# A change to a kernel

A Trainium2 kernel in Tile. Each change is traced through the code before it is run; then its result is given, and at the end why.

## The kernel

This version passes the check below. Parts that the changes do not touch are left out, as marked.

~~~python
from contextlib import ExitStack
import concourse.bass as bass
import concourse.tile as tile
from concourse import bass_isa, mybir
from concourse._compat import with_exitstack
F32 = mybir.dt.float32
AF = mybir.ActivationFunctionType
ALU = mybir.AluOpType
AX = mybir.AxisListType
PSUM = bass.MemoryType.PSUM
DRAM = bass.MemoryType.DRAM
P = 128
# ... lines 13 to 20 left out
def make_identity(nc, pool, out):
    Q = 32
    col, row, same = (pool.tile([P, Q], F32, name=f"id_{k}") for k in ("col", "row", "same"))
# ... lines 24 to 79 left out
        first, last = images(0, B - LAST), images(B - LAST, B)
# ... lines 81 to 146 left out
    T = P // HB
# ... lines 148 to 401 left out
def landmarks(nc, tc, acc, gamma, beta, wqkv, mask, ident, qm, km, pinvT, early):
    B, M = qm.shape[1], qm.shape[3]
    H = mask.shape[1]
    NP = H // 2
# ... lines 406 to 412 left out
    with ExitStack() as ctx:
# ... lines 414 to 416 left out
        def bank():
            return ps.tile([P, GI, M], F32, tag="bank", name="lm_bank")
        def wide(n):
            return [ps.tile([P, W, n], F32, tag="bank", name="lm_bank") for _ in range(2)]
        def tiles(name, n=NT):
# ... lines 422 to 427 left out
        PT = tiles("pt", len(FLIP))
# ... lines 429 to 433 left out
        def project_queries(w):
            q = bank()
# ... lines 436 to 438 left out
        def project_keys(w):
            k = bank()
# ... lines 441 to 445 left out
        def similarities(w):
            s = [bank() for n in range(NP)]
# ... lines 448 to 483 left out
        def squares(k):
            sides = range(2 if k in FLIP else 1)
            ps_ = [bank() for i in sides]
# ... lines 487 to 489 left out
        def fill(k):
            idle_products(nc, bank().rearrange("p i m -> p (i m)"), ident, wqkv, *[3 * P] * k)
        with tc.manual_schedule(
            engines={mybir.EngineType.PE, mybir.EngineType.DVE, mybir.EngineType.Activation, mybir.EngineType.Pool}
        ):
            fill(5)
            for w in range(B // GI):
                p = ps.tile([P, W, P], F32, tag="bank", name="lm_bank")
# ... lines 498 to 537 left out
            def run(*ops):
                blocks = []
                for op, k, it, across in ops:
# ... lines 541 to 544 left out
                    else:
                        out = bank()
# ... lines 547 to 566 left out
            F = list(FLIP)
# ... lines 568 to 572 left out
            def both(k, it):
                return flipped("T", k, it) + straight("PZ", k, it)
            fill(6)
            for it in range(ITERS):
# ... lines 577 to 579 left out
                if it:
                    slots[0] = flipped("E", F[2], old) + slots[0]
                    for place, k in ((9, 2), (7, 1), (4, 0)):
                        slots.insert(place, both(F[k], old))
# ... lines 584 to 599 left out
def conv_lines(nc, pool, conv_w, dram):
    H, _, KS, _ = conv_w.shape
    T = 32
    W = T + KS - 1
    flat = dram.tile([H, T + W], F32, name="cb_flat")
    line = pool.tile([H, T + W], F32, name="cb_line")
# ... lines 606 to 623 left out
def attention_tiles(nc, cp, sp, ps, dram, late, shape, values, conv_w, w_out, b_out, ffn_w, ident):
    N, F = shape
    H = conv_w.shape[0]
    M = P // 2
    DH = F // H
    C = 4
    NP = H // 2
    W2 = 2 * DH
    BF = mybir.dt.bfloat16
# ... lines 633 to 635 left out
    for h in range(H):
        r = PLACE[h] * W2 + h % 2 * DH
        nc.scalar.dma_start(out=wo[r : r + DH], in_=w_out[h * DH : (h + 1) * DH])
    B = values.shape[0]
    none = sp.tile([DH, F], F32, name="at_none")
    nc.vector.memset(none, 0.0)
    for first in (0, DH + N):
        late.append((
            values[:, first : first + DH, :].rearrange("b r f -> r b f"), none[:, None, :].to_broadcast([DH, B, F])
# ... lines 645 to 652 left out
    ones_b = cp.tile([P, P], BF, name="at_onesb")
# ... lines 654 to 657 left out
    for k in range(2):
        a = cp.tile([P, NP, W2, C], BF, name=f"at_top{k}")
        nc.vector.memset(a, 0.0)
        tops.append(a)
        a = cp.tile([P, NP, 2, DH], F32, name=f"at_g{k}")
# ... lines 663 to 672 left out
    minus = cp.tile([P, 2, M], BF, name="at_minus")
    ident_b = cp.tile([P, P], BF, name="at_identb")
# ... lines 675 to 682 left out
def load_rows(nc, pool, t1, b, g):
    F, GC = P, 4 * P
    a = pool.tile([P, GC // P, F], F32, tag="xh", name="at_xh", bufs=3)
    nc.sync.dma_start(out=a, in_=t1[b, g * GC : (g + 1) * GC, F + 4 :].rearrange("(k p) f -> p k f", p=P))
    return a
def attention(nc, tc, t1, gamma, beta, wqkv, ident, mhalf, fixed, xp, rows, qm, km, pinvT, vd, t2, wx, wx_stats, out, ahead):
    B, N, _ = t1.shape
    F = P
    M = km.shape[3]
    H = fixed[0].shape[1] * 2
    DH = F // H
    K = N // P
    C = 4
    Q = K // C
    NP = H // 2
    W2 = 2 * DH
    GC = C * P
    BF = mybir.dt.bfloat16
    with ExitStack() as ctx:
# ... lines 702 to 704 left out
        wk = ctx.enter_context(tc.tile_pool(name="at_wk", bufs=1, reuse_waits="tile"))
        sm = ctx.enter_context(tc.tile_pool(name="at_sm", bufs=2, reuse_waits="tile"))
        ps = ctx.enter_context(tc.tile_pool(name="at_ps", bufs=1, space=PSUM, reuse_waits="tile"))
        def bank(k, shape, dtype=F32):
            return ps.tile(shape, dtype, tag=f"bank{k}", name=f"at_bank{k}")
        def banks(*ks):
            return [bank(k, [P, GC]) for k in ks]
# ... lines 712 to 729 left out
                gr = Group()
                gr.im, gr.g = im, g
                gr.cols = slice(g * GC, (g + 1) * GC)
                im.groups.append(gr)
            return im
        def projected(im):
            im.qm = qm[:, im.b].rearrange("p j m -> p (j m)")
            im.mxq = sm.tile([P, NP, Q], F32, tag="mxq", name="at_mxq")
        def attended(im):
            im.km = km[:, im.b].rearrange("p j m -> p (j m)")
            im.PB = wk.tile([P, NP, M], F32, tag="pb", name="at_pb")
            nc.sync.dma_start(out=im.PB.rearrange("p n m -> p (n m)"), in_=pinvT[im.b])
        def load(gr):
            gr.xh = load_rows(nc, xp, t1, gr.im.b, gr.g)
        def load_sum(gr):
            gr.T = wk.tile([P, C, F + 4], F32, tag="T", name="at_T", bufs=4)
            nc.sync.dma_start(out=gr.T, in_=t1[gr.im.b, gr.cols, 0 : F + 4].rearrange("(k p) f -> p k f", p=P))
        def load_values(gr):
            gr.win = wk.tile([P, NB, F // 2], F32, tag="win", name="at_win", bufs=3)
            rows = vd[gr.im.b]
            for r in range(2):
                nc.sync.dma_start(
                    out=gr.win[half(r)],
                    in_=bass.AP(
                        tensor=rows.tensor, offset=rows.offset + gr.g * GC * F + r * (F // 2),
                        ap=[[F, W], [W2 * F, NB], [1, F // 2]],
                    ),
                )
        def carry_factors(gr):
            gr.nbt = nb = sm.tile([P, 2, C], F32, tag="nb", name="at_nb")
            nc.gpsimd.tensor_tensor(nb[:, 1], gr.T[:, :, F], gr.T[:, :, F + 2], ALU.mult)
            nc.gpsimd.tensor_scalar(nb[:, 0], gr.T[:, :, F + 2], 1.0, None, ALU.add)
        def carry(gr, c, eng):
            x, scale, bias = gr.T[:, c, 0:F], gr.nbt[:, 0, c : c + 1], gr.nbt[:, 1, c : c + 1]
            if eng is nc.scalar:
                nc.scalar.activation(x, x, AF.Identity, bias=bias, scale=scale)
            else:
                eng.tensor_scalar(x, x, scale, bias, ALU.mult, ALU.add)
        def carry_bias(gr):
            x = gr.T[:, :, 0:F]
            nc.gpsimd.tensor_tensor(x, x, bo[:, None, :].to_broadcast([P, C, F]), ALU.add)
        def turn(a, k):
            p = bank(k, [P, C, P])
            for c in range(C):
                nc.tensor.transpose(p[:, c, :], a[:, c, :], ident)
            return p.rearrange("p c n -> p (c n)")
        def turn_rows(gr, k=4):
            gr.px = turn(gr.xh, k)
        def keep_rows(gr):
            gr.xT = wk.tile([P, GC], F32, tag="xT", name="at_xT", bufs=2)
            nc.scalar.activation(gr.xT, gr.px, AF.Identity, bias=beta, scale=gamma)
        def turn_output(gr, k=1):
            gr.pz = turn(gr.z, k)
        def keep_output(gr):
            gr.zT = wk.tile([P, GC], F32, tag="zT", name="at_zT")
            nc.scalar.copy(gr.zT, gr.pz)
        def project_keys(gr, p=None):
            gr.pk = banks(0)[0] if p is None else p
            nc.tensor.matmul(gr.pk, wqkv[:, P : 2 * P], gr.xT, start=True, stop=True)
        def keep_keys(gr):
            gr.KT = kv.tile([P, GC], F32, tag="KT", name="at_KT")
            nc.scalar.copy(gr.KT, gr.pk)
        def project_values(gr, p=None):
            gr.pv = banks(1)[0] if p is None else p
            for c in range(C):
                cs = slice(c * P, (c + 1) * P)
                nc.tensor.matmul(gr.pv[:, cs], gr.xT[:, cs], wqkv[:, 2 * P : 3 * P], start=True, stop=True)
        def keep_projected(gr):
            gr.V = kv.tile([P, C, F], F32, tag="V", name="at_v")
            nc.scalar.copy(gr.V.rearrange("p c f -> p (c f)"), gr.pv)
            rows = vd[gr.im.b, DH + gr.g * GC : DH + (gr.g + 1) * GC, :]
            nc.sync.dma_start(out=rows.rearrange("(k p) f -> p k f", p=P), in_=gr.V)
        def project_queries(gr):
            (gr.pq,) = banks(5)
            nc.tensor.matmul(gr.pq, wqkv[:, 0:P], gr.xT, start=True, stop=True)
        def keep_queries(gr):
            gr.QT = big.tile([P, GC], F32, tag="QT", name="at_QT", bufs=2 * Q + 1)
            nc.scalar.mul(gr.QT, gr.pq, 0.25)
        def turn_split(im):
            r = bank(3, [P, P])
# ... lines 810 to 817 stand in the diff
            im.G = gs[im.b % 2]
            nc.scalar.copy(im.G[:, :, 0, :], g)
        def greatest(gr):
            gr.s = banks(0, 1, 2, 3)
            for n in range(NP):
                nc.tensor.matmul(gr.s[n], gr.im.qm[quarter(n)], gr.KT[quarter(n)], start=True, stop=True)
        def keep_greatest(gr, order=(3, 2, 1, 0)):
            for n in order:
                nc.vector.tensor_reduce(gr.im.mxq[:, n : n + 1, gr.g], gr.s[n], AX.X, ALU.max)
        def shift(im):
            mx = sm.tile([P, NP], F32, tag="mx", name="at_mx")
            nc.vector.tensor_reduce(mx, im.mxq, AX.X, ALU.max)
            part = sm.tile([P, NP], BF, tag="part", name="at_part")
            nc.gpsimd.tensor_scalar(part, mx, -1.0, None, ALU.mult)
            nc.gpsimd.tensor_copy(split[:, :, 0], part)
            nc.gpsimd.tensor_tensor(mx, mx, split[:, :, 0], ALU.add)
            part = sm.tile([P, NP], BF, tag="part", name="at_part")
            nc.gpsimd.tensor_scalar(part, mx, -1.0, None, ALU.mult)
            nc.gpsimd.tensor_copy(split[:, :, 1], part)
            nc.gpsimd.tensor_tensor(mx, mx, split[:, :, 1], ALU.add)
            nc.gpsimd.tensor_scalar(split[:, :, 2], mx, -1.0, None, ALU.mult)
# ... lines 839 to 860 stand in the diff
                nc.scalar.activation(gr.e[:, n].rearrange("p c m -> p (c m)"), gr.s[n], AF.Exp)
        def attend_values(gr, k=5):
            p = bank(k, [P, P])
            for c in range(C):
                for n in range(NP):
                    nc.tensor.matmul(
                        p[quarter(n)], gr.V[:, c, quarter(n)], gr.e[:, n, c, :],
                        start=(c == 0), stop=(c == C - 1), skip_group_check=True,
                    )
            gr.p = p
        def keep_values(gr):
            im, p = gr.im, gr.p
            if gr.g == 0:
                nc.vector.tensor_copy(im.sums, p)
            else:
                nc.vector.tensor_tensor(im.sums, p, im.sums, ALU.add)
        def add_weights(gr, cs, start=False, eng=nc.gpsimd):
            e, total = gr.e, gr.im.total
            if start:
                eng.tensor_tensor(total, e[:, :, cs[0], :], e[:, :, cs[1], :], ALU.add)
                cs = cs[2:]
            for c in cs:
                eng.tensor_tensor(total, total, e[:, :, c, :], ALU.add)
        def convolve(gr, p):
            at = p.rearrange("p k x -> p (k x)")[:, GC // 2 : GC // 2 * 3].rearrange("p (j x) -> p j x", j=2)
            for h in range(H):
                r, i = divmod(h, H // 2)
                nc.tensor.matmul(
                    at[quarter(PLACE[h]), h % 2], bands[half(r), i, :], gr.win[half(r), :, i * DH : (i + 1) * DH],
                    start=True, stop=True, skip_group_check=True,
                )
            gr.cv = at.rearrange("p j (k d) -> p j k d", d=DH)
        def gather(im):
            at = bank(2, [P, C, P])
            nc.tensor.transpose(at[:, 0, :], im.sums, ident)
            for n in range(NP):
                nc.tensor.matmul(at[:, 1, W2 * n : W2 * n + 2], im.total[:, n, :], ones[:, 0:2], start=True, stop=True)
            im.AV = sm.tile([P, NP, DH], F32, tag="av", name="at_av")
            rs = sm.tile([P, NP], F32, tag="rs", name="at_rs")
            nc.vector.reciprocal(rs, at[:, 1, :].rearrange("p (n c) -> p n c", n=NP)[:, :, 0])
            for j in range(2):
                rows = half(j)
                nc.vector.tensor_tensor(
                    im.AV[rows], at[rows, 0, :].rearrange("p (n j d) -> p n j d", n=NP, j=2)[:, :, j, :],
                    rs[rows, :, None].to_broadcast([M, NP, DH]), ALU.mult,
                )
        def compare(gr):
            gr.both = pair()
            gr.s = (*banks(4, 5), gr.both[:, 0], gr.both[:, 1])
            for c in range(C):
                for n in range(NP):
                    nc.tensor.matmul(
                        gr.s[n][:, c * P : (c + 1) * P], gr.QT[quarter(n), c * P : (c + 1) * P],
                        gr.im.km[quarter(n)], start=True, stop=True,
                    )
        def topmost(gr):
            gr.mx = sm.tile([P, NP, C, 2], F32, tag="cmx", name="at_cmx")
            for s, n, k in ((gr.s[1], 1, 1), (gr.both.rearrange("p n x -> p (n x)"), 2, 2), (gr.s[0], 0, 1)):
                nc.vector.tensor_reduce(
                    gr.mx[:, n : n + k].rearrange("p n c j -> p (n c j)"), s.rearrange("p (x m) -> p x m", m=M), AX.X, ALU.max
                )
        def part_top(gr):
            gr.top = top = tops[gr.g % 2]
            mx = gr.mx.rearrange("p n c j -> p n j c")
            nc.gpsimd.tensor_copy(top[:, :, 0:2], mx)
# ... lines 926 to 933 stand in the diff
            gr.tT = wk.tile([P, GC], BF, tag="topT", name="at_topT")
            nc.scalar.copy(gr.tT, gr.pt.rearrange("p c n -> p (c n)"))
        def soften(gr):
            gr.s = banks(0, 1, 2, 3)
            m2 = minus.rearrange("p j m -> p (j m)")
            for n in range(NP):
                nc.tensor.matmul(gr.s[n], m2[quarter(n)], gr.tT[quarter(n)], start=True, stop=False)
            for n in range(NP):
                nc.tensor.matmul(gr.s[n], gr.im.km[quarter(n)], gr.QT[quarter(n)], start=False, stop=True)
        def softened(gr):
            gr.eT = wk.tile([P, NP, GC], F32, tag="eT", name="at_eT")
            for n in range(NP):
                nc.scalar.activation(gr.eT[:, n], gr.s[n], AF.Exp)
        def attend(gr):
            gr.o = banks(4, 5)
            for h in range(H):
                n, j = divmod(h, 2)
                nc.tensor.matmul(
                    gr.o[j][quarter(PLACE[h])], gr.im.G[half(j), n].rearrange("p t d -> p (t d)"), gr.eT[half(j), n, :],
                    start=True, stop=True,
                )
        def divide(gr, k=2):
            t = wk.tile([P, 2, NB, 2, DH], F32, tag="t", name="at_t")
            for j in range(2):
                nc.vector.transpose(t[:, j].rearrange("p k t d -> p (k t d)"), gr.o[j])
            r = bank(k, [P, 2, NB])
            nc.vector.reciprocal(r, t[:, :, :, 1, 0])
            gr.m = wk.tile([P, NB, 2, DH], F32, tag="m", name="at_m")
            nc.vector.tensor_tensor(
                gr.m.rearrange("p k j d -> p j k d"), t[:, :, :, 0, :], r[:, :, :, None].to_broadcast([P, 2, NB, DH]), ALU.mult
            )
        def add_convolved(gr):
            m = gr.m.rearrange("p k j d -> p j k d")
            nc.vector.tensor_tensor(m, gr.cv, m, ALU.add)
        def turn_attended(gr):
            gr.oT = wk.tile([P, GC], F32, tag="oT", name="at_oT")
            nc.vector.transpose(gr.oT, gr.m.rearrange("p k j d -> p (k j d)"))
        def output(gr, k=3):
            gr.po = bank(k, [P, C, F])
            for c in range(C):
                nc.tensor.matmul(gr.po[:, c, :], gr.oT[:, c * P : (c + 1) * P], wo, start=True, stop=True)
        def keep_sum(gr):
            gr.u = wk.tile([P, C, F], F32, tag="u", name="at_u", bufs=2)
            nc.vector.tensor_tensor(gr.u, gr.po, gr.T[:, :, 0:F], ALU.add)
            for a in (t2, out):
                nc.sync.dma_start(out=a[gr.im.b, gr.cols, :].rearrange("(k p) f -> p k f", p=P), in_=gr.u)
        def measure(gr, cs=range(C)):
            if 0 in cs:
                gr.mu = sm.tile([P, C, 2], F32, tag="mu", name="at_mu")
            for c in cs:
                st = sm.tile([P, 6], F32, tag="st", name="at_st")
                nc.vector.bn_stats(st, gr.u[:, c, :])
                nc.vector.bn_aggr(gr.mu[:, c, :], st)
        def factors(gr):
            gr.r3 = r3 = sm.tile([P, C], F32, tag="r3", name="at_r3")
            inv_std(nc, sm, r3, gr.mu[:, :, 1], mhalf, "at3")
            gr.nb = nb = sm.tile([P, C], F32, tag="nb3", name="at_nb3")
            nc.gpsimd.tensor_tensor(nb, gr.mu[:, :, 0], r3, ALU.mult)
            nc.gpsimd.tensor_scalar(nb, nb, -1.0, None, ALU.mult)
        def normalise(gr):
            gr.z = wk.tile([P, C, F], F32, tag="z", name="at_z")
            for c in range(C):
                nc.scalar.activation(
                    gr.z[:, c, :], gr.u[:, c, :], AF.Identity, bias=gr.nb[:, c : c + 1], scale=gr.r3[:, c : c + 1]
                )
        def feed(gr, k=3):
            (gr.pf,) = banks(k)
            nc.tensor.matmul(gr.pf, wfT, gr.zT, start=True, stop=True)
        def keep_feed(gr):
            gr.fx = fx = wk.tile([P, GC], F32, tag="fx", name="at_fx")
            nc.scalar.copy(fx.rearrange("p (l c) -> p c l", l=STEPS), gr.pf.rearrange("p (c l) -> p c l", l=STEPS))
            nc.sync.dma_start(out=wx[gr.im.b, :, :, gr.g, :], in_=fx.rearrange("p (h x) -> p h x", h=2))
        def measure_feed(gr):
            nc.vector.bn_stats(wx_stats[:, gr.im.b * Q + gr.g, :], gr.fx)
        images = {b: prepare(b) for b in range(B)}
        def group(s):
            b, g = divmod(s, Q)
            return images[b].groups[g] if b in images else None
        def fetch(s):
            b, q = divmod(s, Q)
            if q == Q // 2 and b - 1 in images:
                attended(images[b - 1])
            if q == Q - 1 and b + 1 in images:
                projected(images[b + 1])
            if far := group(s + 3):
                load(far)
            if far := group(s + 2 - 2 * Q):
                load_sum(far)
                load_values(far)
        def first_step(s):
            new, after = group(s), group(s + 1)
            both = pair()
            project_keys(new, both[:, 0])
            project_values(new, both[:, 1])
            keep_keys(new)
            turn_rows(after, 4)
            keep_projected(new)
            project_queries(new)
            keep_rows(after)
            keep_queries(new)
            greatest(new)
            keep_greatest(new, range(NP))
            if s == Q - 1:
                shift(new.im)
            fetch(s)
        def second_step(s):
            new, after, mid, was = group(s), group(s + 1), group(s - Q), group(s - Q - 1)
            project_keys(new)
            if not was:
                sums(mid.im)
            project_values(new)
            if was:
                attend_values(was, 3)
            keep_keys(new)
            keep_projected(new)
            if was:
                keep_values(was)
            turn_rows(after)
            keep_rows(after)
            project_queries(new)
# ... lines 1054 to 1060 stand in the diff
            add_weights(mid, (3, 1, 0, 2), mid.g == 0)
            fetch(s)
        def last_step(s):
            b, q = divmod(s, Q)
            mid, was = group(s - Q), group(s - Q - 1)
            first, cur, third, fourth, fifth = (group(s - 2 * Q + d) for d in (1, 0, -1, -2, -3))
            start = q == 0
            if s == (B + 1) * Q:
                kvs.close()
            if not cur:
                idle_products(nc, banks(5)[0], ident, wqkv, 384, 384)
                if fourth:
                    normalise(fourth)
            if first:
                compare(first)
            if cur:
                softened(cur)
            if start and mid:
                measure_feed(group(s - 2 * Q - 4))
                normalise(fifth)
                turn_output(fifth)
                keep_output(fifth)
                sums(mid.im)
                measure(fourth)
                factors(fourth)
                turn_split(mid.im)
            if first:
                topmost(first)
                carry_factors(first)
                carry(first, 2, nc.gpsimd)
            if start and was:
                gather(was.im)
            if first:
                part_top(first)
                carry(first, 3, nc.gpsimd)
            if third:
                output(third, 0)
                keep_sum(third)
                measure(third, (0, 1))
            if not cur:
                idle_products(nc, banks(5)[0], ident, wqkv, 384, 384)
            if fifth:
                feed(fifth, 1)
# ... lines 1104 to 1110 stand in the diff
            if cur and fourth:
                normalise(fourth)
            if cur:
                attend(cur)
            if mid:
                add_weights(mid, (3, 1, 0), mid.g == 0)
            if cur:
                convolve(cur, pair())
                divide(cur, 3)
            if first:
                turn_top(first)
                keep_top(first)
            if cur:
                add_convolved(cur)
            if mid:
                attend_values(mid)
                keep_values(mid)
            if fourth:
                turn_output(fourth, 4)
                keep_output(fourth)
            if first:
                carry(first, 0, nc.scalar)
                carry(first, 1, nc.scalar)
                soften(first)
            if cur:
                turn_attended(cur)
            if third:
                measure(third, (2, 3))
                factors(third)
            if first:
                carry_bias(first)
            if fifth:
                measure_feed(fifth)
            if mid:
                add_weights(mid, (2,), eng=nc.vector)
            fetch(s)
            ahead(s - B * Q)
        def step(s):
            b, q = divmod(s, Q)
            new, after, mid, was = group(s), group(s + 1), group(s - Q), group(s - Q - 1)
            first, cur, third, fourth, fifth, sixth = (group(s - 2 * Q + d) for d in (1, 0, -1, -2, -3, -4))
            start = q == 0
            if first:
                compare(first)
            if cur:
                softened(cur)
            project_keys(new)
            if start:
                sums(mid.im)
            project_values(new)
            if s == 2 * Q - 1:
                attend_values(was, 3)
                keep_values(was)
            if first:
                topmost(first)
            if sixth:
                measure_feed(sixth)
            if fourth:
                measure(fourth, (0,))
            keep_keys(new)
            keep_projected(new)
            project_queries(new)
            if start and was:
                gather(was.im)
            if fourth:
                measure(fourth, (1,))
            keep_queries(new)
            if start:
# ... lines 1179 to 1201 stand in the diff
            if third:
                keep_sum(third)
            if fourth:
                measure(fourth, (2, 3))
            if cur:
                attend(cur)
            if first:
                keep_top(first)
            add_weights(mid, (3, 1, 0), mid.g == 0)
            if fourth:
                factors(fourth)
            add_weights(mid, (2,))
            if q == Q - 1:
                shift(new.im)
            if cur:
                convolve(cur, pair())
                divide(cur)
            if fifth:
                feed(fifth)
            if after:
                turn_rows(after)
            if fifth:
                keep_feed(fifth)
            if after:
                keep_rows(after)
            if first:
                carry(first, 0, nc.scalar)
            attend_values(mid)
            if cur:
                add_convolved(cur)
            keep_values(mid)
            if first:
                soften(first)
                carry(first, 1, nc.scalar)
                carry_bias(first)
            if cur:
                turn_attended(cur)
            fetch(s)
        with tc.manual_schedule(
            engines={mybir.EngineType.PE, mybir.EngineType.DVE, mybir.EngineType.Activation, mybir.EngineType.Pool}
        ):
            projected(images[0])
            for g, a in enumerate(rows):
                group(g).xh = a
            turn_rows(group(0), 4)
            keep_rows(group(0))
            for s in range(Q * (B + 2) + 3):
                (first_step if s < Q else second_step if s < 2 * Q - 1 else step if s < Q * B else last_step)(s)
def half_image(nc, wx, w, b, h, i, k):
    g = slice(k * 4, (k + 1) * 4)
    nc.sync.dma_start(
        out=w[:, i, g].rearrange("p g l c -> p (g l c)"), in_=wx[b, :, h, g, :].rearrange("p g x -> p (g x)")
    )
def recurrence(nc, tc, wx, wx_stats, t2, v, gamma, beta, ident, mhalf, out, early, filler):
    B, H = wx.shape[:2]
    N = t2.shape[1]
    L = STEPS
    CH = N // L
    C = 16
    G = CH // C
    S = 4
    NB = L // S
    GI = 2
    LANES = 4
    WARM = 12
    AGREE = 2.0 ** -18
    NG = B // GI
    ALL = WARM + L
    APART = 5
    with ExitStack() as ctx:
        cp = ctx.enter_context(tc.tile_pool(name="rc_c", bufs=1))
        vT = cp.tile([P, P], F32, name="rc_vT")
        scale = cp.tile([P, 1], F32, name="rc_scale")
        shift = cp.tile([P, 1], F32, name="rc_shift")
        res = cp.tile([P, NG], F32, name="rc_res")
        with ExitStack() as fast:
            wp = fast.enter_context(tc.tile_pool(name="rc_wp", bufs=1))
            yp_ = fast.enter_context(tc.tile_pool(name="rc_yp", bufs=1))
            tp = fast.enter_context(tc.tile_pool(name="rc_tp", bufs=10))
            ps_z = fast.enter_context(tc.tile_pool(name="rc_psz", bufs=4, space=PSUM))
# ... lines 1282 to 1390 left out
def in_order(nc, tc, wx, t2, vT, scale, shift, ident, out):
    B, H = wx.shape[:2]
# ... lines 1393 to 1490 left out
        with tc.tile_pool(name="first", bufs=1) as first:
# ... lines 1492 to 1538 left out
~~~

## The check

Each version is built for the chip and then run in the instruction-level simulator with its race detector on. The run must end, and the outputs must be finite and agree with the reference within bounds. A version can fail by a data race, a semaphore race, a deadlock, NaN or inf, wrong values, a read of memory that it has not written, or a refusal by the build. The simulator fills memory that was never written with NaN and refuses most reads of bytes that still belong to an earlier tile. Tile gives a tile its slot at its first write; tiles of one tag take their slots in the order in which the code first writes them, while other ready work may be reordered; a deadlock over slots is found when the kernel is built. The race detector takes semaphore waits and drains, with what follows from them, as order. Queue order serves between TensorE's matmuls and transposes, except in the row-tile case below; on another engine it does not order a compute instruction's write after an earlier compute instruction's read, whatever the distance. It also counts as data races, when nothing orders them, two engines on one PSUM bank and 32-partition quadrant, reads included; two matmuls from different row tiles of one tiling mode into one bank and quadrant; and two Pool instructions in which different Q7 cores both read or both write the same 16 partitions, the cores being counted from each operand's start partition. A wait on an engine's compute instruction covers its earlier compute instructions. Most reads of SBUF or PSUM bytes last written under another tensor's name are refused, padding included.

## Change 1, to the kernel above

~~~diff
--- before.py
+++ after.py
@@ -810,8 +810,8 @@
             nc.tensor.transpose(r, split.rearrange("p n s -> p (n s)"), ident)
             im.minus = wk.tile([P, P], BF, tag="minus", name="at_minus3")
             nc.scalar.copy(im.minus, r)
-        def spread_values(im):
-            g = bank(2, [P, NP, DH])
+        def spread_values(im, k=2):
+            g = bank(k, [P, NP, DH])
             for n in range(NP):
                 for j in range(2):
                     nc.tensor.matmul(g[half(j), n], im.PB[half(j), n, :], im.AV[half(j), n], start=True, stop=True)
@@ -839,22 +839,23 @@
         def sums(im):
             im.sums = sm.tile([P, P], F32, tag="sums", name="at_sums")
             im.total = wk.tile([P, NP, P], F32, tag="total", name="at_total", bufs=2)
-        def weigh(gr, ks=(4, 5)):
+        def shift_weights(gr, ks=(4, 5)):
             both = pair()
-            s = (*banks(*ks), both[:, 0], both[:, 1])
+            s = gr.s = (*banks(*ks), both[:, 0], both[:, 1])
             im = gr.im
             for n in range(NP):
                 nc.tensor.matmul(
                     s[n].rearrange("p (c m) -> p c m", c=C), ones_b[n * W2 : n * W2 + 3, :],
                     im.minus[n * W2 : n * W2 + 3, None, :].to_broadcast([3, C, P]), start=True, stop=False,
                 )
+        def weigh(gr):
+            im, s = gr.im, gr.s
             for c in range(C):
                 for n in range(NP):
                     nc.tensor.matmul(
                         s[n][:, c * P : (c + 1) * P], gr.KT[quarter(n), c * P : (c + 1) * P],
                         im.qm[quarter(n)], start=False, stop=(c == C - 1),
                     )
-            gr.s = s
         def weights(gr, order=range(NP)):
             gr.e = wk.tile([P, NP, C, P], F32, tag="e", name="at_e")
             for n in order:
@@ -926,8 +927,8 @@
             nc.gpsimd.tensor_tensor(mx, mx, top[:, :, 0:2], ALU.subtract)
             nc.gpsimd.tensor_copy(top[:, :, 2:4], mx)
             nc.gpsimd.tensor_tensor(top[:, :, 4:6], mx, top[:, :, 2:4], ALU.subtract)
-        def turn_top(gr):
-            gr.pt = bank(2, [P, C, P], BF)
+        def turn_top(gr, k=2):
+            gr.pt = bank(k, [P, C, P], BF)
             for c in range(C):
                 nc.tensor.transpose(gr.pt[:, c, :], gr.top[:, :, :, c].rearrange("p n s -> p (n s)"), ident_b)
         def keep_top(gr):
@@ -1054,7 +1055,11 @@
             keep_queries(new)
             if not was:
                 turn_split(mid.im)
+            if was:
+                shift_weights(mid)
             greatest(new)
+            if not was:
+                shift_weights(mid)
             weigh(mid)
             keep_greatest(new, range(NP))
             weights(mid)
@@ -1104,7 +1109,8 @@
             if start and was:
                 spread_values(was.im)
             if mid:
-                weigh(mid, (2, 3))
+                shift_weights(mid, (2, 3))
+                weigh(mid)
                 weights(mid, (2, 3, 1, 0))
             if fifth:
                 keep_feed(fifth)
@@ -1179,23 +1185,26 @@
                 turn_split(mid.im)
             if fifth:
                 normalise(fifth)
+            if not start:
+                shift_weights(mid)
             greatest(new)
             if first:
+                part_top(first)
                 carry_factors(first)
                 carry(first, 2, nc.gpsimd)
+            if start:
+                shift_weights(mid)
             weigh(mid)
             keep_greatest(new)
             if first:
-                part_top(first)
+                turn_top(first, 3)
             if third:
-                output(third)
+                output(third, 2)
             weights(mid)
             if first:
                 carry(first, 3, nc.gpsimd)
             if start and was:
-                spread_values(was.im)
-            if first:
-                turn_top(first)
+                spread_values(was.im, 3)
             if fifth:
                 turn_output(fifth)
                 keep_output(fifth)
~~~

### Trace

1. The diff, hunk by hunk.
 - `spread_values(im, k=2)`: the bank of its PSUM tile `g` becomes a parameter.
 - `weigh` splits into `shift_weights` (allocates `pair()` and two banks, stores `gr.s`, issues the `start=True` matmuls) and `weigh` (the `start=False` matmuls).
 - `turn_top(gr, k=2)`: the bank of `gr.pt` becomes a parameter.
 - `second_step`: `shift_weights(mid)` goes before `greatest(new)` if `was`, otherwise after it.
 - `last_step`: `shift_weights(mid, (2, 3))` followed directly by `weigh(mid)`.
 - `step`: `shift_weights(mid)` goes before `greatest(new)` if not `start`, otherwise after it. `part_top(first)` goes before the carry. `turn_top(first, 3)` moves up, `output(third, 2)` changes bank, and `spread_values(was.im, 3)` changes bank.

2. Accumulation across the split. `shift_weights` writes `s[n]` with `start=True, stop=False` over all 512 columns and 128 partitions. `weigh` then adds with `start=False`. In between, `greatest(new)` may write `banks(0, 1, 2, 3)` with `start=True`. Does that clear the bits of `gr.s`? The Trainium skill's PSUM page says that a first_mm matmul clears only the bank it targets. `gr.s` holds banks 4, 5 and the two of `pair()`; the existing `compare` holds the same set, and the existing order of `greatest` then `weigh` had both sets alive. The bits survive.

3. Row tiles. In `shift_weights` the operands start at partition `n * W2`, that is 0, 32, 64 and 96, and they go to `s[n]`. `weigh` uses `quarter(n)` into the same `s[n]`. `quarter` is in left-out lines; by its use it is the block of 32 partitions numbered n. One row tile per bank, as in the lines before the split. The interleaved `greatest` goes to other banks. No two row tiles meet in one bank.

4. `im.minus` before its read. In `second_step` with `was` absent, `turn_split(mid.im)` precedes `shift_weights`. With `was` present (s from Q+1), `im.minus` was written at s = Q. In `step`, `start` has `turn_split(mid.im)` above and later q read the same image's tile. The `minus` tag has one slot, and its next tile is written one image later, after the last `shift_weights` of the old one. This closes.

5. Slots in `second_step`, s = Q+1. Bank 4: `turn_rows(after)` is followed by `keep_rows(after)`. Bank 5: `project_queries(new)` is followed by `keep_queries(new)`. Both reads come before `shift_weights(mid)`. The pair's previous tile was last read by `weights(mid)` of the step before. Banks 0 and 1 are read by `keep_keys` and `keep_projected`, bank 3 by `keep_values(was)`, all before `greatest`. No older tile has a reader behind the new writer.

6. Slots in `step` without `start`, for example s = 2Q+1. `compare(first)` takes 4, 5 and the pair, and `topmost(first)` reads them. `project_queries` takes 5, and `keep_queries` reads it. `shift_weights` then takes 4, 5 and the pair. `greatest` takes 0 to 3, and `keep_greatest(new)` reads 3, 2, 1, 0. `turn_top(first, 3)` takes 3 after that read, and `output(third, 2)` takes 2 after that read. `turn_output(fifth)` takes 1 and `keep_output` reads it. `attend(cur)` takes 4 and 5 after `weights(mid)`. `divide(cur)` takes 2 after `keep_sum(third)` has read `gr.po`. `feed(fifth)` takes 3 after `keep_top(first)`. Every old tile has its last reader ahead of the next first write. A non-start trip runs through.

7. `part_top` moved up. It reads `gr.mx`, written by `topmost(first)` earlier in the step, and writes `tops[gr.g % 2]`, whose previous reader is `turn_top` of the group two steps back. Its own reader, `turn_top(first, 3)`, comes after. `carry_factors` and `carry` touch `gr.T` and `gr.nbt`, so the swap among Pool instructions affects no shared operand. This closes.

8. Slots in `step` with `start`. First such trip: s = 2Q, q = 0. `was` = group(Q-1) exists, and `first` = group(1) exists. Order in the code:
 - `turn_split` takes bank 3, read by its scalar copy.
 - `greatest(new)` takes bank 3, read by `keep_greatest(new)`.
 - `turn_top(first, 3)` takes bank 3 as `gr.pt`.
 - `weights(mid)` on ScalarE.
 - `spread_values(was.im, 3)` takes bank 3 as `g`, then `nc.scalar.copy(im.G[:, :, 0, :], g)`.
 - Later, after `attend(cur)`: `keep_top(first)`, which is `nc.scalar.copy(gr.tT, gr.pt...)`.
 Does anything read `gr.pt` before `spread_values` writes? Its only reader is `keep_top`. The diff fills lines 1179 to 1200 completely, and `keep_top(first)` stands below them.

9. The wait cycle. The pool is `bufs=1`, so tag `bank3` has one slot. The first spread matmul on TensorE waits for the release of `gr.pt`, which needs the ScalarE copy in `keep_top`. That copy stands on ScalarE behind the `im.G` copy. The `im.G` copy waits for the spread matmuls. The ScalarE queue is strict FIFO, and the code runs inside `tc.manual_schedule` naming PE and Activation, read here as keeping code order. `attend(cur)`, which also reads `im.G`, sits before `keep_top` as well, but the cycle closes without it. TensorE waits on ScalarE and ScalarE on TensorE.

10. Did the former order have this? Before the change, `spread_values(was.im)` took bank 2 and its copy followed at once. `turn_top(first)` took bank 2 next, with `keep_top` as the only remaining reader, and `output(third)` sat in bank 3. No tile was overtaken. The swap of the two calls, both now on bank 3, creates the cycle.

11. Is the trip reached? `step` runs for 2Q-1 ≤ s < Q*B, so s = 2Q needs B ≥ 3. B is not printed as a number. The `start` branches in `step` and the `sixth` group only make sense with more than two images.

12. `last_step`. `shift_weights(mid, (2, 3))` followed by `weigh(mid)` issues the same matmuls in the same order. `spread_values(was.im)` and `turn_top(first)` keep bank 2, with the spread copy before `turn_top`. Nothing changes there.

13. Weighing. The split accumulation and the earlier shifts close on separate banks. The one fault is bank 3 at s = 2Q: `g` waits for `gr.pt`, whose reader stands behind the reader of `g` on ScalarE. It is met on every schedule that keeps the written order, and a slot cycle is found at build, before any value or race is judged. The remaining doubts are the meaning of `manual_schedule` and B. The forecast is a deadlock.

Verdict before the run: it deadlocks (chance of passing: 4 in 100).

### Result

The version deadlocked.

~~~text
DeadlockException: Deadlock detected!
Tile at_T_20873 (needed by I-20874, InstDMACopy from kernel.py::746) is waiting for a slot of tag 'T' of pool 'at_wk' (bufs=4); all of that tag's slots are held by at_T_20093, at_T_20269, at_T_20475, at_T_20664.
Tile at_pb_21324 (needed by I-21325, InstDMACopy from kernel.py::741) is waiting for a slot of tag 'pb' of pool 'at_wk' (bufs=1); all of that tag's slots are held by at_pb_19915.
Tile at_win_20666 (needed by I-20667, InstDMACopy from kernel.py::751) is waiting for a slot of tag 'win' of pool 'at_wk' (bufs=3); all of that tag's slots are held by at_win_20095, at_win_20271, at_win_20477.
Tile at_xh_20662 (needed by I-20663, InstDMACopy from kernel.py::686) is waiting for a slot of tag 'xh' of pool 'at_x' (bufs=3); all of that tag's slots are held by at_xh_20091, at_xh_20267, at_xh_20473.
Tile at_bank3_20389 (needed by I-20390, InstMatmult from kernel.py::817) is waiting for a slot of tag 'bank3' of pool 'at_ps' (bufs=1); all of that tag's slots are held by at_bank3_20378.
If the tiles on a line above must be live at the same time, raise bufs= for their tag or give some of them another tag.
  line 1544, in kernel: with tile.TileContext(nc) as tc:
~~~

## Trying a fix

Step 9 found it: `at_bank3_20389`, first written at line 817 by the `spread_values` matmul, waits for `at_bank3_20378`, which is `gr.pt`. The repair must give `g` another bank; bank 0 is free once `keep_greatest(new)` has read it, whereas bank 2 holds `gr.po`.

~~~diff
--- before.py
+++ after.py
@@ -1205,5 +1205,5 @@
                 carry(first, 3, nc.gpsimd)
             if start and was:
-                spread_values(was.im, 3)
+                spread_values(was.im, 0)
             if fifth:
                 turn_output(fifth)
~~~

Bank 0 last held `new.s[0]`, read on VectorE by `keep_greatest(new)` before the spread, and is next taken by `soften(first)`, after the copy to `im.G`. So `gr.pt` keeps bank 3 until `keep_top` without blocking the spread. Semaphore waits around those reads also separate the row tiles. `output(third, 2)` and `turn_output` stay on banks 2 and 1. A race in the split weighing, hidden by the build failure, remains the chief but small risk. Chance of passing: 90 in 100.

The patched version passed the check.

The run confirms that `g` on bank 0 ends the cycle; it was not made on a chip. The patch cures the fault. It gives up the change's bank 3 for `g`, which now waits for the last reduction of `keep_greatest(new)`. The try's "must give `g` another bank" is too strong: by the code, moving `turn_top(first, 3)` behind the spread on `start` trips would also end the cycle, though that was not run. That bank 0 is next taken by `soften(first)` supposes that `pair()`, which stands in left-out lines and serves `convolve` in between, does not use it. "bank 2 holds `gr.po`" is true only where `third` exists, so not at s = 2Q.

## Why change 1 failed

The deciding rule is in the check's text: a tile takes its slot at its first write, in code order within a tag. With one slot, a later tile therefore needs the earlier tile's last reader to run first. The Trainium skill's TensorE page gives the strict FIFO of ScalarE; together with the code order that `tc.manual_schedule` is read to keep there, it closes the cycle. What protected these lines before was that `g` claimed its bank ahead of `gr.pt`, in the order of their two ScalarE copies.

On a chip. The build stops while the instructions are being ordered, so no program exists and nothing reaches a chip.

The trace in hindsight. The forecast was right; steps 8 and 9 decided it. One slip: step 6 takes "for example s = 2Q+1" and then lists "`turn_output(fifth)` takes 1". There `fifth` is group(-2), which is absent; it first exists at s = 2Q+3. `feed(fifth)` falls away likewise, and the closure still holds.

Step 3 rested on the unprinted `quarter`, and steps 2, 3, 5 and 6 took the unprinted `pair()` to have banks of its own. Step 9 took `manual_schedule` to keep code order, and step 11 guessed that B is at least 3. The reported bank 3 edge shows that such a trip is built, and it supports the ordering. The patched version keeps the split accumulation and the early shifts and passes, which supports both, though no run tested either alone.

To carry over. When a change reorders the tiles of a tag or moves a tile to another tag, check that the last use of the tile whose slot is needed does not stand, on any engine that keeps its order, behind something that waits for the later tile. Trace the conditional trips, such as `start and was`, apart from the ordinary ones.
